# Reordering of one pipeline step on the tensor, scalar and vector engines: output projection, its transpose and the x transpose moved around the two score halves

A Trainium2 kernel in raw Bass, reviewed for correctness before it was run.

## The reference

~~~python
import numpy as np
import jax
import jax.numpy as jnp
def _softmax(x, axis=-1):
    return jax.nn.softmax(x, axis=axis)
def _gelu(x):
    return jax.nn.gelu(x, approximate=True)
def _silu(x):
    return jax.nn.silu(x)
def _sigmoid(x):
    return jax.nn.sigmoid(x)
def _layernorm(x, axis=-1, eps=1e-05):
    m = jnp.mean(x, axis=axis, keepdims=True)
    v = jnp.var(x, axis=axis, keepdims=True)
    return (x - m) / jnp.sqrt(v + eps)
def _scatter_add(tgt, idx, src, axis=0):
    return tgt.at[idx].add(src)
def _segment_sum(src, seg, n):
    return jax.ops.segment_sum(src, seg, n)
kernel_name = 'mk_hybrid_d1_jaxref_r8_847b2b'
def setup_inputs(seed: int=0):
    np.random.seed(seed)
    _w = jnp.asarray
    def _L0_attn_a_setup():
        import jax, jax.numpy as jnp
        import numpy as np
        DIM = 256
        HEADS = 16
        HEAD_DIM = DIM // HEADS
        CHUNK = 128
        B, N = (4, 256)
        def _rmsnorm(x, w, eps):
            return x * jax.lax.rsqrt(jnp.mean(x * x, axis=-1, keepdims=True) + eps) * w
        def _weight_quant(w):
            scale = 1.0 / jnp.clip(jnp.mean(jnp.abs(w)), 1e-05, None)
            q = jnp.clip(jnp.round(w * scale), -1.0, 1.0) / scale
            return w + jax.lax.stop_gradient(q - w)
        def _forward(x, qkv_w, qkv_norm_w, proj_w, proj_norm_w, norm_w, s):
            Bb, Nn, C = x.shape
            H, D, T = (HEADS, HEAD_DIM, CHUNK)
            nc = Nn // T
            eps = jnp.finfo(x.dtype).eps
            scale = D ** (-0.5)
            h = _rmsnorm(x, qkv_norm_w, eps)
            qkv = h @ _weight_quant(qkv_w).T
            qkv = qkv.reshape(Bb, Nn, 3, H, D)
            q, k, v = (qkv[:, :, 0], qkv[:, :, 1], qkv[:, :, 2])
            def chunks(t):
                return t.reshape(Bb, nc, T, H, D).transpose(1, 0, 3, 2, 4)
            qc, kc, vc = (chunks(q), chunks(k), chunks(v))
            tt = jnp.arange(T, dtype=x.dtype)
            lam_t = jnp.exp(-s[:, None] * tt)
            lam_rev = jnp.exp(-s[:, None] * (T - tt))
            diff = tt[:, None] - tt[None, :]
            mask = jnp.where(diff >= 0, jnp.exp(-s[:, None, None] * diff), 0.0)
            lam_T = jnp.exp(-s * T)[:, None, None]
            def step(S, qkv_c):
                qi, ki, vi = qkv_c
                scores = jnp.einsum('bhtd,bhsd,hts->bhts', qi, ki, mask)
                intra = jnp.einsum('bhts,bhsd->bhtd', scores, vi)
                cross = jnp.einsum('bhtd,ht,bhde->bhte', qi, lam_t, S)
                o = scale * (intra + cross)
                kv = jnp.einsum('bhtd,ht,bhte->bhde', ki, lam_rev, vi)
                return (lam_T * S + kv, o)
            S0 = jnp.zeros((Bb, H, D, D), x.dtype)
            _, outs = jax.lax.scan(step, S0, (qc, kc, vc))
            out = outs.transpose(1, 0, 3, 2, 4).reshape(Bb, Nn, C)
            out = _rmsnorm(out, norm_w, 1e-06)
            out = _rmsnorm(out, proj_norm_w, eps) @ _weight_quant(proj_w).T
            return out
        key = jax.random.key(seed)
        ks = jax.random.split(key, 3)
        x = jax.random.normal(ks[0], (B, N, DIM), jnp.float32)
        bound = float(1.0 / np.sqrt(DIM))
        qkv_w = jax.random.uniform(ks[1], (3 * DIM, DIM), jnp.float32, -bound, bound)
        proj_w = jax.random.uniform(ks[2], (DIM, DIM), jnp.float32, -bound, bound)
        return {'x': x, 'qkv_w': qkv_w, 'qkv_norm_w': jnp.ones((DIM,), jnp.float32), 'proj_w': proj_w, 'proj_norm_w': jnp.ones((DIM,), jnp.float32), 'norm_w': jnp.ones((DIM,), jnp.float32), 's': jnp.full((HEADS,), 0.02, jnp.float32)}
    _L0_attn_a_in = _L0_attn_a_setup()
    def _L0_attn_b_setup():
        import jax, jax.numpy as jnp
        import numpy as np
        H = 16
        CHUNK = 64
        EPS = 1e-05
        def _forward(x, wq, wk, wv, wo, fq1_w, fq1_b, fq2_w, fq2_b, fk1_w, fk1_b, fk2_w, fk2_b, norm_w):
            B, L, D = x.shape
            dk = D // H
            def proj(w):
                return (x @ w.T).reshape(B, L, H, dk).transpose(0, 2, 1, 3)
            q, k, v = (proj(wq), proj(wk), proj(wv))
            q = (q @ fq1_w.T + fq1_b) * (q @ fq2_w.T + fq2_b)
            k = (k @ fk1_w.T + fk1_b) * (k @ fk2_w.T + fk2_b)
            scale = dk ** (-0.5)
            n = L // CHUNK
            qc = q.reshape(B, H, n, CHUNK, dk) * scale
            kc = k.reshape(B, H, n, CHUNK, dk)
            vc = v.reshape(B, H, n, CHUNK, dk)
            kv = jnp.einsum('bhncd,bhnce->bhnde', kc, vc)
            kv = jnp.cumsum(kv, axis=2)
            kv = jnp.concatenate([jnp.zeros_like(kv[:, :, :1]), kv[:, :, :-1]], axis=2)
            inter = jnp.einsum('bhncd,bhnde->bhnce', qc, kv)
            s = jnp.einsum('bhncd,bhnmd->bhncm', qc, kc)
            mask = jnp.tril(jnp.ones((CHUNK, CHUNK), bool))
            s = jnp.where(mask, s, 0.0)
            intra = jnp.einsum('bhncm,bhnmd->bhncd', s, vc)
            o = (inter + intra).reshape(B, H, L, dk)
            o = o * jax.lax.rsqrt(jnp.mean(o * o, axis=-1, keepdims=True) + EPS) * norm_w
            o = o.transpose(0, 2, 1, 3).reshape(B, L, D)
            return o @ wo.T
        key = jax.random.key(seed)
        ks = jax.random.split(key, 16)
        B, L, D = (2, 512, 256)
        dk = D // H
        g = 2 ** (-2.5)
        def xav(k, n):
            lim = g * np.sqrt(6.0 / (2 * n))
            return jax.random.uniform(k, (n, n), jnp.float32, -lim, lim)
        return {'x': jax.random.normal(ks[0], (B, L, D), jnp.float32), 'wq': xav(ks[1], D), 'wk': xav(ks[2], D), 'wv': xav(ks[3], D), 'wo': xav(ks[4], D), 'fq1_w': xav(ks[5], dk), 'fq1_b': jnp.zeros((dk,), jnp.float32), 'fq2_w': xav(ks[6], dk), 'fq2_b': jnp.zeros((dk,), jnp.float32), 'fk1_w': xav(ks[7], dk), 'fk1_b': jnp.zeros((dk,), jnp.float32), 'fk2_w': xav(ks[8], dk), 'fk2_b': jnp.zeros((dk,), jnp.float32), 'norm_w': jnp.ones((dk,), jnp.float32)}
    _L0_attn_b_in = _L0_attn_b_setup()
    def _L0_ffn_setup():
        import jax, jax.numpy as jnp
        import numpy as np
        B, S, H, E, D, K = (2, 256, 256, 8, 256, 2)
        key = jax.random.key(seed)
        ks = jax.random.split(key, 4)
        return {'x': jax.random.normal(ks[0], (B, S, H), jnp.float32), 'router_w': jax.random.normal(ks[1], (H, E), jnp.float32) / np.sqrt(H).astype(np.float32), 'router_b': jnp.zeros((E,), jnp.float32), 'expert_w': jax.random.normal(ks[2], (E, H, D), jnp.float32) / np.sqrt(H).astype(np.float32), 'expert_b': jnp.zeros((E, D), jnp.float32), 'out_w': jax.random.normal(ks[3], (D, D), jnp.float32) / np.sqrt(D).astype(np.float32), 'out_b': jnp.zeros((D,), jnp.float32)}
    _L0_ffn_in = _L0_ffn_setup()
    _d = {'L0_attn_a_x': _L0_attn_a_in['x'], 'L0_attn_a_qkv_w': _L0_attn_a_in['qkv_w'], 'L0_attn_a_qkv_norm_w': _L0_attn_a_in['qkv_norm_w'], 'L0_attn_a_proj_w': _L0_attn_a_in['proj_w'], 'L0_attn_a_proj_norm_w': _L0_attn_a_in['proj_norm_w'], 'L0_attn_a_norm_w': _L0_attn_a_in['norm_w'], 'L0_attn_a_s': _L0_attn_a_in['s'], 'L0_attn_b_wq': _L0_attn_b_in['wq'], 'L0_attn_b_wk': _L0_attn_b_in['wk'], 'L0_attn_b_wv': _L0_attn_b_in['wv'], 'L0_attn_b_wo': _L0_attn_b_in['wo'], 'L0_attn_b_fq1_w': _L0_attn_b_in['fq1_w'], 'L0_attn_b_fq1_b': _L0_attn_b_in['fq1_b'], 'L0_attn_b_fq2_w': _L0_attn_b_in['fq2_w'], 'L0_attn_b_fq2_b': _L0_attn_b_in['fq2_b'], 'L0_attn_b_fk1_w': _L0_attn_b_in['fk1_w'], 'L0_attn_b_fk1_b': _L0_attn_b_in['fk1_b'], 'L0_attn_b_fk2_w': _L0_attn_b_in['fk2_w'], 'L0_attn_b_fk2_b': _L0_attn_b_in['fk2_b'], 'L0_attn_b_norm_w': _L0_attn_b_in['norm_w'], 'L0_ffn_router_w': _L0_ffn_in['router_w'], 'L0_ffn_router_b': _L0_ffn_in['router_b'], 'L0_ffn_expert_w': _L0_ffn_in['expert_w'], 'L0_ffn_expert_b': _L0_ffn_in['expert_b'], 'L0_ffn_out_w': _L0_ffn_in['out_w'], 'L0_ffn_out_b': _L0_ffn_in['out_b']}
    _x0 = _d['L0_attn_a_x']
    _d['L0_attn_a_x'] = jax.random.normal(jax.random.fold_in(jax.random.key(seed), 1), (1, 1024, 256), dtype=_x0.dtype)
    del _x0
    return _d
def reference(L0_attn_a_x, L0_attn_a_qkv_w, L0_attn_a_qkv_norm_w, L0_attn_a_proj_w, L0_attn_a_proj_norm_w, L0_attn_a_norm_w, L0_attn_a_s, L0_attn_b_wq, L0_attn_b_wk, L0_attn_b_wv, L0_attn_b_wo, L0_attn_b_fq1_w, L0_attn_b_fq1_b, L0_attn_b_fq2_w, L0_attn_b_fq2_b, L0_attn_b_fk1_w, L0_attn_b_fk1_b, L0_attn_b_fk2_w, L0_attn_b_fk2_b, L0_attn_b_norm_w, L0_ffn_router_w, L0_ffn_router_b, L0_ffn_expert_w, L0_ffn_expert_b, L0_ffn_out_w, L0_ffn_out_b):
    def _L0_attn_a_ref(x, qkv_w, qkv_norm_w, proj_w, proj_norm_w, norm_w, s):
        import jax, jax.numpy as jnp
        import numpy as np
        DIM = 256
        HEADS = 16
        HEAD_DIM = DIM // HEADS
        CHUNK = 128
        B, N = (4, 256)
        def _rmsnorm(x, w, eps):
            return x * jax.lax.rsqrt(jnp.mean(x * x, axis=-1, keepdims=True) + eps) * w
        def _weight_quant(w):
            scale = 1.0 / jnp.clip(jnp.mean(jnp.abs(w)), 1e-05, None)
            q = jnp.clip(jnp.round(w * scale), -1.0, 1.0) / scale
            return w + jax.lax.stop_gradient(q - w)
        def _forward(x, qkv_w, qkv_norm_w, proj_w, proj_norm_w, norm_w, s):
            Bb, Nn, C = x.shape
            H, D, T = (HEADS, HEAD_DIM, CHUNK)
            nc = Nn // T
            eps = jnp.finfo(x.dtype).eps
            scale = D ** (-0.5)
            h = _rmsnorm(x, qkv_norm_w, eps)
            qkv = h @ _weight_quant(qkv_w).T
            qkv = qkv.reshape(Bb, Nn, 3, H, D)
            q, k, v = (qkv[:, :, 0], qkv[:, :, 1], qkv[:, :, 2])
            def chunks(t):
                return t.reshape(Bb, nc, T, H, D).transpose(1, 0, 3, 2, 4)
            qc, kc, vc = (chunks(q), chunks(k), chunks(v))
            tt = jnp.arange(T, dtype=x.dtype)
            lam_t = jnp.exp(-s[:, None] * tt)
            lam_rev = jnp.exp(-s[:, None] * (T - tt))
            diff = tt[:, None] - tt[None, :]
            mask = jnp.where(diff >= 0, jnp.exp(-s[:, None, None] * diff), 0.0)
            lam_T = jnp.exp(-s * T)[:, None, None]
            def step(S, qkv_c):
                qi, ki, vi = qkv_c
                scores = jnp.einsum('bhtd,bhsd,hts->bhts', qi, ki, mask)
                intra = jnp.einsum('bhts,bhsd->bhtd', scores, vi)
                cross = jnp.einsum('bhtd,ht,bhde->bhte', qi, lam_t, S)
                o = scale * (intra + cross)
                kv = jnp.einsum('bhtd,ht,bhte->bhde', ki, lam_rev, vi)
                return (lam_T * S + kv, o)
            S0 = jnp.zeros((Bb, H, D, D), x.dtype)
            _, outs = jax.lax.scan(step, S0, (qc, kc, vc))
            out = outs.transpose(1, 0, 3, 2, 4).reshape(Bb, Nn, C)
            out = _rmsnorm(out, norm_w, 1e-06)
            out = _rmsnorm(out, proj_norm_w, eps) @ _weight_quant(proj_w).T
            return out
        return _forward(x, qkv_w, qkv_norm_w, proj_w, proj_norm_w, norm_w, s)
    def _L0_attn_b_ref(x, wq, wk, wv, wo, fq1_w, fq1_b, fq2_w, fq2_b, fk1_w, fk1_b, fk2_w, fk2_b, norm_w):
        import jax, jax.numpy as jnp
        import numpy as np
        H = 16
        CHUNK = 64
        EPS = 1e-05
        def _forward(x, wq, wk, wv, wo, fq1_w, fq1_b, fq2_w, fq2_b, fk1_w, fk1_b, fk2_w, fk2_b, norm_w):
            B, L, D = x.shape
            dk = D // H
            def proj(w):
                return (x @ w.T).reshape(B, L, H, dk).transpose(0, 2, 1, 3)
            q, k, v = (proj(wq), proj(wk), proj(wv))
            q = (q @ fq1_w.T + fq1_b) * (q @ fq2_w.T + fq2_b)
            k = (k @ fk1_w.T + fk1_b) * (k @ fk2_w.T + fk2_b)
            scale = dk ** (-0.5)
            n = L // CHUNK
            qc = q.reshape(B, H, n, CHUNK, dk) * scale
            kc = k.reshape(B, H, n, CHUNK, dk)
            vc = v.reshape(B, H, n, CHUNK, dk)
            kv = jnp.einsum('bhncd,bhnce->bhnde', kc, vc)
            kv = jnp.cumsum(kv, axis=2)
            kv = jnp.concatenate([jnp.zeros_like(kv[:, :, :1]), kv[:, :, :-1]], axis=2)
            inter = jnp.einsum('bhncd,bhnde->bhnce', qc, kv)
            s = jnp.einsum('bhncd,bhnmd->bhncm', qc, kc)
            mask = jnp.tril(jnp.ones((CHUNK, CHUNK), bool))
            s = jnp.where(mask, s, 0.0)
            intra = jnp.einsum('bhncm,bhnmd->bhncd', s, vc)
            o = (inter + intra).reshape(B, H, L, dk)
            o = o * jax.lax.rsqrt(jnp.mean(o * o, axis=-1, keepdims=True) + EPS) * norm_w
            o = o.transpose(0, 2, 1, 3).reshape(B, L, D)
            return o @ wo.T
        return _forward(x, wq, wk, wv, wo, fq1_w, fq1_b, fq2_w, fq2_b, fk1_w, fk1_b, fk2_w, fk2_b, norm_w)
    def _L0_ffn_ref(x, router_w, router_b, expert_w, expert_b, out_w, out_b):
        import jax, jax.numpy as jnp
        import numpy as np
        B, S, H, E, D, K = (2, 256, 256, 8, 256, 2)
        num_experts = expert_w.shape[0]
        router_logits = jnp.einsum('bsh,he->bse', x, router_w) + router_b
        router_probs = jax.nn.softmax(router_logits, axis=-1)
        top_k_probs, top_k_indices = jax.lax.top_k(router_probs, K)
        top_k_probs = top_k_probs / jnp.sum(top_k_probs, axis=-1, keepdims=True)
        onehot = jax.nn.one_hot(top_k_indices, num_experts, dtype=x.dtype)
        gates = jnp.einsum('bsk,bske->bse', top_k_probs, onehot)
        expert_out = jax.nn.gelu(jnp.einsum('bsh,ehd->ebsd', x, expert_w) + expert_b[:, None, None, :])
        combined = jnp.einsum('bse,ebsd->bsd', gates, expert_out)
        return jnp.einsum('bsd,df->bsf', combined, out_w) + out_b
    x = L0_attn_a_x
    x = x + _L0_attn_a_ref(_layernorm(x, axis=-1), L0_attn_a_qkv_w, L0_attn_a_qkv_norm_w, L0_attn_a_proj_w, L0_attn_a_proj_norm_w, L0_attn_a_norm_w, L0_attn_a_s)
    x = x + _L0_ffn_ref(_layernorm(x, axis=-1), L0_ffn_router_w, L0_ffn_router_b, L0_ffn_expert_w, L0_ffn_expert_b, L0_ffn_out_w, L0_ffn_out_b)
    x = x + _L0_attn_b_ref(_layernorm(x, axis=-1), L0_attn_b_wq, L0_attn_b_wk, L0_attn_b_wv, L0_attn_b_wo, L0_attn_b_fq1_w, L0_attn_b_fq1_b, L0_attn_b_fq2_w, L0_attn_b_fq2_b, L0_attn_b_fk1_w, L0_attn_b_fk1_b, L0_attn_b_fk2_w, L0_attn_b_fk2_b, L0_attn_b_norm_w)
    x = x + _L0_ffn_ref(_layernorm(x, axis=-1), L0_ffn_router_w, L0_ffn_router_b, L0_ffn_expert_w, L0_ffn_expert_b, L0_ffn_out_w, L0_ffn_out_b)
    return x
_drawn_inputs = setup_inputs
def setup_inputs(seed=0):
    import zlib
    import numpy as np
    out = dict(_drawn_inputs(seed))
    spreads = {'L0_attn_a_qkv_norm_w': (1.0, 0.2),
     'L0_attn_a_proj_norm_w': (1.0, 0.2),
     'L0_attn_a_norm_w': (1.0, 0.2),
     'L0_attn_a_s': (0.019999999552965164, 0.2),
     'L0_attn_b_fq1_b': (0.0, 0.1),
     'L0_attn_b_fq2_b': (0.0, 0.1),
     'L0_attn_b_fk1_b': (0.0, 0.1),
     'L0_attn_b_fk2_b': (0.0, 0.1),
     'L0_attn_b_norm_w': (1.0, 0.594),
     'L0_ffn_router_b': (0.0, 0.1),
     'L0_ffn_expert_b': (0.0, 0.1),
     'L0_ffn_out_b': (0.0, 0.1)}
    factors = {'L0_attn_b_fk2_w': 2.975}
    for name, (base, spread) in spreads.items():
        noise = np.random.default_rng([zlib.crc32(name.encode()), seed]).standard_normal(out[name].shape)
        drawn = base * np.exp(spread * noise) if base else spread * noise
        out[name] = jnp.asarray(drawn.astype(out[name].dtype))
    for name, factor in factors.items():
        out[name] = (out[name] * factor).astype(out[name].dtype)
    return out
~~~

## The kernel before

This version passed the check below.

Parts that the change does not touch are left out, as marked.

~~~python
from contextlib import ExitStack
import numpy as np
import concourse.bass as bass
from concourse import mybir
F32 = mybir.dt.float32
F32R = mybir.dt.float32r
U32 = mybir.dt.uint32
ALU = mybir.AluOpType
ACT = mybir.ActivationFunctionType
AX = mybir.AxisListType
P = 128
T = 1024
D = 256
KH = D // P
HEADS = 16
DH = D // HEADS
NT = T // P
E = 8
GROUPS = E * D // 512
SLOTS = HEADS
EPS32 = float(np.finfo(np.float32).eps)
LN_EPS = 1e-5
NORM_EPS = 1e-6
HEAD_EPS = 1e-5
QK_SCALE = DH ** -0.5
C_ID, C_ONE, C_CAUSAL, C_DIFF, C_BLOCK, C_TT, C_PAIR, C_IOTA, C_EVEN, C_ODD, C_SECOND, C_REV, C_END = (
    0, 128, 256, 384, 512, 640, 768, 896, 904, 905, 906, 907, 908)
S_DECAY, S_HNORM, S_ROUTER, S_S, S_END = 0, 2, 3, 19, 35
# ... lines 29 to 32 left out
def build(nc, x, cst, small, rows, wqkv, wproj, bdiag, wq, wk, wv, wo, wexp, bexp, wout, out):
    with ExitStack() as ctx:
        def sb(name, shape, dt=F32):
            return ctx.enter_context(nc.sbuf_tensor(name, shape, dt))
        def sem(name):
            return ctx.enter_context(nc.semaphore(name))
        def psum(name, shape):
            return ctx.enter_context(nc.psum_tensor(name, shape, F32))
        S = psum("S", [P, 4 * 512])
        TA = psum("TA", [P, 512])
        TF = psum("TF", [P, 512])
        EX = psum("EX", [P, 2, 512])
# ... lines 45 to 172 left out
        G_STEPS = 8
        def since(eng, s, n):
            if not isinstance(n, int) or n > 0:
                eng.wait_ge(s, n)
        def steps(eng, step, between):
            step(0, "a", None, "a", False, False)
            between()
            step(1, "a", "a", "a", True, False)
            with eng.Fori(2, NT - 1) as n:
                step(n, "a", "a", "a", True, True)
            step(NT - 1, "a", "a", "b", True, True)
            step(NT, "b", "a", "b", True, True)
            with eng.Fori(NT + 1, 2 * NT - 1) as n:
                step(n, "b", "b", "b", True, True)
            step(2 * NT - 1, "b", "b", None, True, True)
            step(2 * NT, None, "b", None, True, True)
            step(2 * NT + 1, None, None, None, False, True)
        block = ctx.enter_context(nc.Block())
        @block.sync
# ... lines 192 to 212 left out
        def _(pool):
# ... lines 214 to 220 left out
            def start(kind, n):
                since(pool, at_v, n)
                since(pool, at_u, n + 1)
                if kind == "a":
                    pool.tensor_tensor(rs_a[:], var_a[:], mhalf[:, 0:1], ALU.pow).then_inc(s_pow, 1)
                    pool.wait_ge(s_pow, n + 1)
                    pool.tensor_tensor(rs_a[:], rs_a[:], wmean[:, 0:1], ALU.mult).then_inc(at_rs, 1)
                else:
                    pool.tensor_tensor(rs_a[:], var_a[:], mhalf[:, 0:1], ALU.pow).then_inc(at_rs, 1)
            def decayed_k(n):
# ... lines 231 to 240 left out
            def norms(kind, n):
                if kind == "a":
# ... lines 243 to 245 left out
                    pool.tensor_tensor(r2m[:], r2[:, 0:1], wmean[:, 1:2], ALU.mult).then_inc(at_r2, 1)
                else:
                    since(pool, at_u2, n + 1)
                    pool.tensor_tensor(r2[:], u2[:], mhalf[:], ALU.pow).then_inc(at_r2, 1)
            def own_heads(kind, n):
                since(pool, at_state, n + 1)
                state, sbd = (state_a, sbd_a) if kind == "a" else (state_b, sbd_b)
                pool.tensor_tensor(sbd[:], state[:], c[:, C_BLOCK:C_BLOCK + P].unsqueeze(1).to_broadcast([P, KH, P]),
                                   ALU.mult).then_inc(at_sbd, 1)
# ... lines 255 to 257 left out
            def biased_x(u):
                since(pool, f_x, u)
                pool.tensor_tensor(xr[:], xc[:], rw[:, R_OUTB:R_OUTB + D], ALU.add).then_inc(f_xr, 1)
            def step(n, kind, last, front, mix, tail):
                if front:
                    start(front, n + 1)
# ... lines 264 to 273 left out
                if front == "a":
                    decayed_q(n + 1)
                if mix:
                    biased_x(n - 1)
            def between():
# ... lines 279 to 294 left out
        def _(act):
# ... lines 296 to 311 left out
                act.wait_ge(s_mean, 2)
                act.activation(tern2, wproj_f[:].rearrange("p k n -> p (k n)"), ACT.Copy,
                               scale=wscale[:, 1:2]).then_inc(s_scaled, 1)
            def hi_h(n):
                since(act, at_hT, n + 1)
                act.activation(h_hi[:], S[:, 0:D], ACT.Copy).then_inc(at_hi, 1)
            def hi_x(u):
                since(act, f_T, u + 1)
                act.activation(x_hi[:], TF[:, D:2 * D], ACT.Copy).then_inc(f_hi, 1)
            def evac_qk(kind, n):
                since(act, at_rs, n + 1)
                if kind == "a":
                    since(act, at_proj, n + 1)
                    act.activation(qk[:, 0:D], S[:, 0:D], ACT.Copy, scale=rs_a[:, 0:1]).then_inc(at_qk, 1)
                    act.activation(qk[:, D:2 * D], S[:, D:2 * D], ACT.Copy, scale=rs_a[:, 0:1]).then_inc(at_qk, 1)
            def evac_v(kind, n):
                v0 = 2 * D if kind == "a" else 4 * D
                since(act, at_projv, n + 1)
                act.activation(v[:], S[:, v0:v0 + D], ACT.Copy, scale=rs_a[:, 0:1]).then_inc(at_v, 1)
            def evac_qT(n):
                since(act, at_turned, 2 * n + 1)
                act.activation(qT[:], S[:, 1536:1536 + D].rearrange("p (k t) -> p k t", k=KH), ACT.Copy).then_inc(at_qT, 1)
            def squares(kind, n):
                since(act, at_o, n + 1)
                if kind == "a":
                    act.activation(o_sb[:], TA[:, 0:D], ACT.Copy).then_inc(at_ocopy, 1)
                    since(act, at_ocopy, n + 1)
                    act.activation(sq[:], o_sb[:], ACT.Square, accum_out=sums[:, 0:1]).then_inc(at_sq, 1)
                else:
                    act.activation(sq[:], TA[:, 0:D], ACT.Square).then_inc(at_sq, 1)
            def squares_z(n):
                    since(act, at_z1, n + 1)
                    act.activation(sq2[:], z1[:], ACT.Square, accum_out=sums[:, 1:2]).then_inc(s_sq2, 1)
            def hi_z(n):
                since(act, at_zT, n + 1)
                act.activation(z_hi[:], TA[:, 0:D], ACT.Copy).then_inc(at_zhi, 1)
            def tanh(u):
                since(act, f_d, u + 1)
                act.activation(th[:], dl[:], ACT.Tanh, scale=0.5).then_inc(f_th, 1)
            def gelu(u, g):
                since(act, f_ex, GROUPS * u + g + 1)
                act.activation(hb[:, g, :], EX[:, g % 2, :], ACT.Gelu_apprx_tanh).then_inc(f_gelu, 1)
            def hi_a(u):
                since(act, f_aT, u + 1)
                act.activation(a_hi[:], TF[:, 0:D], ACT.Copy).then_inc(f_ahi, 1)
            def step(n, kind, last, front, mix, tail):
                if last:
                    hi_z(n - 1)
                if tail:
                    gelu(n - 2, 2)
                if mix:
                    hi_x(n - 1)
                if front:
                    hi_h(n + 1)
                if tail:
                    gelu(n - 2, 3)
                if front:
                    evac_qk(front, n + 1)
                if mix:
                    tanh(n - 1)
                    gelu(n - 1, 0)
                if tail:
                    hi_a(n - 2)
                if kind:
                    squares(kind, n)
                if front:
                    evac_qT(n + 1)
                    evac_v(front, n + 1)
                if kind == "a":
                    squares_z(n)
                if mix:
                    gelu(n - 1, 1)
            def between():
                act.activation(wr_hi[:], sm[:, S_ROUTER:S_ROUTER + KH * E].rearrange("p (k e) -> p k e", k=KH), ACT.Copy)
                act.activation(pair[:], c[:, C_PAIR:C_PAIR + P], ACT.Copy)
                act.wait_ge(ld_be, 16)
                act.wait_ge(s_fill, 1)
                act.activation(be[0:2, :], be_f[:], ACT.Copy).then_inc(s_be, 1)
                act.wait_ge(ld_wout, 16)
                act.activation(wout_hi[:], wout_f[:], ACT.Copy)
                act.wait_ge(ld_b, 16 * 5)
                act.activation(wb_hi[:, :, 4 * D:5 * D], wv_f[:], ACT.Copy)
                act.wait_ge(s_fold, 1)
                act.activation(wb_hi[:, :, 0:4 * D], S[:].rearrange("p (k n) -> p k n", k=KH), ACT.Copy)
                act.wait_ge(s_wos, 1)
                act.activation(wo_hi[:], wo_s[:], ACT.Copy).then_inc(s_bhi, 1)
            act.wait_ge(ld_wproj, 16)
            second_ternary()
            hi_h(0)
            evac_qk("a", 0)
            evac_v("a", 0)
            evac_qT(0)
            act.wait_ge(ld_e, 16)
            act.activation(we_hi[:], we_f[:], ACT.Copy).then_inc(s_ehi, 1)
            steps(act, step, between)
        @block.tensor
        def _(pe):
            pe.wait_ge(ld_c, 16)
            for m in range(2):
                pe.wait_ge(s_abs, m + 1)
                pe.matmul((TA, TF)[m][:, 0:1], c[:, C_ONE:C_ONE + P], absum[:, m:m + 1], start=True, stop=True).then_inc(s_sum, 1)
            def turn_h(n):
                since(pe, at_h, n + 1)
                since(pe, at_p, 2 * n - 1)
                for k in range(KH):
                    last = pe.transpose(S[:, P * k:P * k + P], hn[:, P * k:P * k + P], ident)
                last.then_inc(at_hT, 1)
            def project(kind, n, part):
                if part == "qk":
                    since(pe, at_hi, n + 1)
                    since(pe, at_lo, n + 1)
                w_hi, w_lo, width = (wqkv_t, None, 3 * D) if kind == "a" else (wb_hi, wb_lo, 5 * D)
                passes = [(h_hi, w_hi), (h_lo, w_hi)] + ([(h_hi, w_lo)] if w_lo is not None else [])
                n0, n1, done = (0, width - D, at_proj) if part == "qk" else (width - D, width, at_projv)
                for k in range(KH):
                    for i, (h, w) in enumerate(passes):
                        for c0 in range(n0, n1, 512):
                            c1 = min(c0 + 512, n1)
                            last = pe.matmul(S[:, c0:c1], h[:, P * k:P * k + P], w[:, k, c0:c1],
                                             start=(k == 0 and i == 0), stop=(k == KH - 1 and i == len(passes) - 1))
                last.then_inc(done, 1)
            def turn_qk(n):
                since(pe, at_qk, 2 * n + 2)
                for base, m in ((1536, 0), (0, 1)):
                    for f in range(KH):
                        last = pe.transpose(S[:, base + P * f:base + P * f + P],
                                            qk[:, D * m + P * f:D * m + P * f + P], ident)
                    last.then_inc(at_turned, 1)
            def scores(n, half, u=None, last_z=False):
                if half == 0:
                    since(pe, at_qT, n + 1)
                    since(pe, at_kT, n + 1)
                    since(pe, at_v, n + 1)
                for m in range(8):
                    i, j = m // 2, 2 * half + m % 2
                    rows_j = slice(32 * j, 32 * j + 32)
                    last = pe.matmul(S[:, 512 * j + P * i:512 * j + P * i + P], kT[rows_j, i % 2, i // 2, :],
                                     qT[rows_j, i // 2, :], start=True, stop=True)
                    if m == 7:
                        last.then_inc(at_sc, 1)
                    elif u is not None:
                        expert(u, 2 + half, m)
                    if m == 3 and last_z:
                        turn_z(n - 1)
            def state_products(kind, n):
                since(pe, at_x, n)
                since(pe, at_sbd, n + 1)
                q, sbd = (qT, sbd_b) if kind == "b" else (qTl, sbd_a)
                if kind == "a":
                    since(pe, at_ql, n + 1)
                    since(pe, at_kl, n + 1)
                for f in range(KH):
                    pe.matmul(TA[:, P * f:P * f + P], q[:, f, :], sbd[:, f, :], start=(f == 0), stop=False,
                              skip_group_check=True)
                for f in range(KH):
                    lhs = qk[:, D + P * f:D + P * f + P] if kind == "b" else kl[:, P * f:P * f + P]
                    last = pe.matmul(TA[:, D + P * f:D + P * f + P], lhs, v[:, P * f:P * f + P], start=False, stop=True,
                                     skip_group_check=True)
                last.then_inc(at_kv, 1)
            def heads(n, half, u=None):
                if half == 0:
                    since(pe, at_state, n + 1)
                since(pe, at_p, 2 * n + 1 + half)
                for m in range(8):
                    j, i = 2 * half + m // 4, m % 4
                    h = head_of(j, i)
                    last = pe.matmul(TA[:, DH * h:DH * h + DH], pr[:, 4 * j + i, :], v[:, DH * h:DH * h + DH],
                                     start=False, stop=True, skip_group_check=True)
                    if m < 7 and u is not None:
                        expert(u, half, m)
                if half == 1:
                    last.then_inc(at_o, 1)
            def turn_z(n):
                since(pe, at_z2, n + 1)
                for k in range(KH):
                    last = pe.transpose(TA[:, P * k:P * k + P], z2[:, P * k:P * k + P], ident)
                last.then_inc(at_zT, 1)
            def project_out(kind, n):
                since(pe, at_zhi, n + 1)
                since(pe, at_zlo, n + 1)
                w_hi, w_lo = (wproj_t, None) if kind == "a" else (wo_hi, wo_lo)
                passes = [(z_hi, w_hi), (z_lo, w_hi)] + ([(z_hi, w_lo)] if w_lo is not None else [])
                for k in range(KH):
                    for i, (z, w) in enumerate(passes):
                        last = pe.matmul(TA[:, D:2 * D], z[:, P * k:P * k + P], w[:, k, :],
                                         start=(k == 0 and i == 0), stop=(k == KH - 1 and i == len(passes) - 1))
                last.then_inc(at_y, 1)
            def turn_x(u):
                since(pe, f_xn, u + 1)
                for k in range(KH):
                    last = pe.transpose(TF[:, D + P * k:D + P * k + P], xn[:, P * k:P * k + P], ident)
                last.then_inc(f_T, 1)
            def router(u):
                since(pe, f_hi, u + 1)
                since(pe, f_lo, u + 1)
                for k in range(KH):
                    for i, (h, w) in enumerate(((x_hi, wr_hi), (x_hi, wr_lo), (x_lo, wr_hi))):
                        last = pe.matmul(TF[:, D:D + E], h[:, P * k:P * k + P], w[:, k, :],
                                         start=(k == 0 and i == 0), stop=(k == KH - 1 and i == 2))
                last.then_inc(f_lg, 1)
            def expert(u, g, m):
                cols = slice(512 * g, 512 * g + 512)
                if m == 0:
                    since(pe, f_gelu, GROUPS * u + g - 1)
                    pe.matmul(EX[:, g % 2, :], pair[:], be[:, cols], start=True, stop=False)
                else:
                    k, i = (m - 1) // 3, (m - 1) % 3
                    h, w = ((x_hi, we_hi), (x_hi, we_lo), (x_lo, we_hi))[i]
                    last = pe.matmul(EX[:, g % 2, :], h[:, P * k:P * k + P], w[:, k, cols],
                                     start=False, stop=(m == 6))
                    if m == 6:
                        last.then_inc(f_ex, 1)
            def experts(u, g):
                for m in range(7):
                    expert(u, g, m)
            def turn_a(u, last_tile):
                since(pe, f_acc, E * u + E)
                if not last_tile:
                    since(pe, f_g, G_STEPS * (u + 1) + 1)
                for k in range(KH):
                    last = pe.transpose(TF[:, P * k:P * k + P], acc[:, 1, P * k:P * k + P], ident)
                last.then_inc(f_aT, 1)
            def mix_out(u):
                since(pe, f_ahi, u + 1)
                since(pe, f_alo, u + 1)
                for k in range(KH):
                    for i, (h, w) in enumerate(((a_hi, wout_hi), (a_hi, wout_lo), (a_lo, wout_hi))):
                        last = pe.matmul(TF[:, 0:D], h[:, P * k:P * k + P], w[:, k, :],
                                         start=(k == 0 and i == 0), stop=(k == KH - 1 and i == 2))
                last.then_inc(f_y, 1)
            def step(n, kind, last, front, mix, tail):
                if kind:
                    scores(n, 0, n - 2 if tail else None, last is not None)
                elif tail:
                    if last:
                        turn_z(n - 1)
                    experts(n - 2, 2)
                if last:
                    project_out(last, n - 1)
                if kind:
                    scores(n, 1, n - 2 if tail else None)
                elif tail:
                    experts(n - 2, 3)
                if mix:
                    turn_x(n - 1)
                if front:
                    turn_h(n + 1)
                if kind:
                    state_products(kind, n)
                if front:
                    project(front, n + 1, "qk")
                if mix:
                    router(n - 1)
                if kind:
                    heads(n, 0, n - 1 if mix else None)
                elif mix:
                    experts(n - 1, 0)
                if tail:
                    turn_a(n - 2, not mix)
                if kind:
                    heads(n, 1, n - 1 if mix else None)
                elif mix:
                    experts(n - 1, 1)
                if front:
                    turn_qk(n + 1)
                    project(front, n + 1, "v")
                if tail:
                    mix_out(n - 2)
            def between():
                pe.wait_ge(ld_b, 16 * 5)
                since(pe, at_qT, 2)
                since(pe, at_v, 2)
                since(pe, at_kT, 2)
                for k in range(KH):
                    for m, w in enumerate((wq_n, wk_n, wq_n, wk_n)):
                        for f in range(KH):
                            last = pe.matmul(S[:, 1024 * k + D * m + P * f:1024 * k + D * m + P * f + P],
                                             w[:, f, P * k:P * k + P], bd[:, m, :], start=True, stop=True)
                last.then_inc(s_fold, 1)
                pe.wait_ge(s_blo, 1)
                pe.wait_ge(s_bhi, 1)
                pe.wait_ge(s_elo, 2)
                pe.wait_ge(s_be, 2)
            pe.wait_ge(s_tern, 1)
            turn_h(0)
            project("a", 0, "qk")
            project("a", 0, "v")
            turn_qk(0)
            pe.wait_ge(s_tern, 2)
            steps(pe, step, between)
        @block.vector
        def _(dve):
            dve.wait_ge(ld_sm, 16)
            dve.tensor_scalar(neg_s[:], sm[:, S_S:S_S + HEADS], -1.0, None, ALU.mult).then_inc(s_neg, 1)
            dve.tensor_scalar(neg_sf[:], sm[:, S_DECAY:S_DECAY + KH], -1.0, None, ALU.mult).then_inc(s_neg, 1)
            def mean_magnitude(m, loaded, w, count):
                dve.wait_ge(loaded, 16)
                dve.tensor_reduce(absum[:, m:m + 1], w[:].rearrange("p k n -> p (k n)"), AX.X, ALU.add,
                                  apply_absolute_value=True).then_inc(s_abs, 1)
                dve.wait_ge(s_sum, m + 1)
# ... lines 612 to 615 left out
            def ternary(m, src, width, dst):
                dve.wait_ge(s_scaled, m + 1)
                dve.tensor_scalar(tern_lt[:, 0:width], src, -0.5, None, ALU.is_lt).then_inc(s_lt, 1)
                dve.wait_ge(s_lt, 2 * m + 2)
                dve.scalar_tensor_tensor(out=dst, in0=src, scalar=0.5, in1=tern_lt[:, 0:width], op0=ALU.is_gt,
                                         op1=ALU.subtract).then_inc(s_tern, 1)
            def tile_of(kind, n):
                src, slot = (xs, n) if kind == "a" else (xf, n - NT)
                return src[:, slot, :] if isinstance(slot, int) else src[:, bass.ds(slot, 1), :]
            def prep(kind, n):
                xt = tile_of(kind, n)
# ... lines 627 to 631 left out
                if kind == "a":
# ... lines 633 to 635 left out
                    dve.scalar_tensor_tensor(out=hn[:], in0=xt, scalar=mv_a[:, 0:1], in1=rw[:, R_QKVN:R_QKVN + D],
                                             op0=ALU.subtract, op1=ALU.mult).then_inc(at_h, 1)
                else:
                    dve.tensor_scalar(var_a[:], mv_a[:, 1:2], LN_EPS, None, ALU.add).then_inc(at_u, 1)
                    since(dve, at_hT, n)
                    dve.tensor_scalar(hn[:], xt, mv_a[:, 0:1], None, ALU.subtract).then_inc(at_h, 1)
            def lo_h(n):
                since(dve, at_hi, n + 1)
# ... lines 644 to 653 left out
            def even_odd_k(n):
                since(dve, at_turned, 2 * n + 2)
                dve.tensor_tensor(kT[:].rearrange("p e k t -> p e (k t)"),
                                  S[:, 0:D].unsqueeze(1).to_broadcast([P, 2, D]),
                                  c[:, C_EVEN:C_EVEN + 2].unsqueeze(2).to_broadcast([P, 2, D]),
                                  ALU.mult).then_inc(at_kT, 1)
            def mask(kind, n, half):
                if True:
                    since(dve, at_sc, 2 * n + 1 + half)
                    m = (decay[:, 8 * half:8 * half + 8, :] if kind == "a" else
                         causal.unsqueeze(1).to_broadcast([P, 8, P]))
                    dve.tensor_tensor(pr[:, 8 * half:8 * half + 8, :],
                                      S[:, 1024 * half:1024 * half + 1024].rearrange("p (s t) -> p s t", t=P), m,
                                      ALU.mult).then_inc(at_p, 1)
            def outputs(kind, n):
                if kind == "a":
                    since(dve, at_ocopy, n + 1)
                    dve.tensor_tensor(z2[:], o_sb[:], norm2[:], ALU.mult).then_inc(at_z2, 1)
                    dve.tensor_tensor(z1[:], o_sb[:], rw[:, R_NORM:R_NORM + D], ALU.mult).then_inc(at_z1, 1)
                else:
                    since(dve, at_sq, n + 1)
                    dve.tensor_reduce(u2[:], sq[:].rearrange("p (h d) -> p h d", d=DH), AX.X, ALU.add).then_inc(at_u1, 1)
# ... lines 676 to 678 left out
            def output_scales(kind, n):
                if kind == "a":
# ... lines 681 to 685 left out
                    dve.scalar_tensor_tensor(out=u2[:, 0:1], in0=sums[:, 1:2], scalar=1.0 / D, in1=u1[:],
                                             op0=ALU.mult, op1=ALU.add).then_inc(at_u2, 1)
                else:
                    since(dve, at_r2, n + 1)
                    dve.tensor_tensor(z2[:].rearrange("p (h d) -> p h d", d=DH),
                                      TA[:, 0:D].rearrange("p (h d) -> p h d", d=DH),
                                      r2[:].unsqueeze(2).to_broadcast([P, HEADS, DH]), ALU.mult).then_inc(at_z2, 1)
            def add_state(kind, n):
                since(dve, at_sbd, n + 1)
                since(dve, at_kv, n + 1)
                if kind == "a":
# ... lines 697 to 700 left out
                    last.then_inc(at_state, 1)
                else:
                    dve.tensor_tensor(state_b[:], state_b[:], TA[:, D:2 * D].rearrange("p (f t) -> p f t", f=KH),
                                      ALU.add).then_inc(at_state, 1)
            def lo_z(n):
                since(dve, at_zhi, n + 1)
                dve.tensor_tensor(z_lo[:], TA[:, 0:D], z_hi[:].bitcast(F32), ALU.subtract).then_inc(at_zlo, 1)
            def residual_a(kind, n):
                xt = tile_of(kind, n)
                since(dve, f_xr, n)
                since(dve, at_y, n + 1)
                if kind == "a":
                    since(dve, at_r2, n + 1)
                    dve.scalar_tensor_tensor(out=xc[:], in0=TA[:, D:2 * D], scalar=r2m[:, 0:1], in1=xt,
                                             op0=ALU.mult, op1=ALU.add).then_inc(at_x, 1)
                else:
                    dve.tensor_tensor(xc[:], TA[:, D:2 * D], xt, ALU.add).then_inc(at_x, 1)
            def stats_x(u):
                since(dve, at_x, u + 1)
                dve.bn_stats(st_f[:], xc[:]).then_inc(f_st, 1)
# ... lines 721 to 723 left out
                since(dve, f_mv, u + 1)
                dve.tensor_scalar(var_f[:], mv_f[:, 1:2], LN_EPS, None, ALU.add).then_inc(f_u, 1)
            def norm_x(u):
                since(dve, f_T, u)
                since(dve, f_rs, u + 1)
                dve.tensor_scalar(xn[:], xc[:], mv_f[:, 0:1], rs_f[:, 0:1], ALU.subtract, ALU.mult).then_inc(f_xn, 1)
            def lo_x(u):
                since(dve, f_hi, u + 1)
                dve.tensor_tensor(x_lo[:], TF[:, D:2 * D], x_hi[:].bitcast(F32), ALU.subtract).then_inc(f_lo, 1)
            def choose(u):
                since(dve, f_lg, u + 1)
                dve.tensor_tensor(lg[:], TF[:, D:D + E], rw[:, R_RB:R_RB + E], ALU.add).then_inc(f_g, 1)
                since(dve, f_g, G_STEPS * u + 1)
                dve.sem_inc(passed, 1)
                dve.max(m8[:], lg[:]).then_inc(f_g, 1)
                since(dve, f_g, G_STEPS * u + 2)
                dve.tensor_tensor(dl[:], m8[:, 0:1], m8[:, 1:2], ALU.subtract).then_inc(f_d, 1)
                dve.max_index(ix[:], m8[:], lg[:]).then_inc(f_g, 1)
                since(dve, f_g, G_STEPS * u + 3)
                dve.tensor_copy(ixf[:], ix[:, 0:2]).then_inc(f_g, 1)
                since(dve, f_th, u + 1)
                dve.tensor_scalar(g12[:, 0:1], th[:], 0.5, 0.5, ALU.mult, ALU.add)
                dve.tensor_scalar(g12[:, 1:2], th[:], -0.5, 0.5, ALU.mult, ALU.add).then_inc(f_g, 1)
                since(dve, f_g, G_STEPS * u + 5)
                for i in range(2):
                    dve.tensor_scalar(oh[:, i, :], c[:, C_IOTA:C_IOTA + E], ixf[:, i:i + 1], g12[:, i:i + 1],
                                      ALU.is_equal, ALU.mult).then_inc(f_g, 1)
                since(dve, f_g, G_STEPS * u + 7)
                dve.tensor_tensor(gates[:], oh[:, 0, :], oh[:, 1, :], ALU.add).then_inc(f_g, 1)
                since(dve, f_g, G_STEPS * u + 8)
            def combine(u, g):
                since(dve, f_gelu, GROUPS * u + g + 1)
                for e in (2 * g, 2 * g + 1):
                    h = hb[:, g, D * (e % 2):D * (e % 2) + D]
                    if e == 0:
                        since(dve, f_aT, u)
                        dve.tensor_scalar(acc[:, 0, :], h, gates[:, 0:1], None, ALU.mult).then_inc(f_acc, 1)
                    else:
                        since(dve, f_acc, E * u + e)
                        dve.scalar_tensor_tensor(out=acc[:, e % 2, :], in0=h, scalar=gates[:, e:e + 1],
                                                 in1=acc[:, (e + 1) % 2, :], op0=ALU.mult, op1=ALU.add).then_inc(f_acc, 1)
            def lo_a(u):
                since(dve, f_ahi, u + 1)
                dve.tensor_tensor(a_lo[:], TF[:, 0:D], a_hi[:].bitcast(F32), ALU.subtract).then_inc(f_alo, 1)
            def residual_f(u):
                xt = xf[:, u, :] if isinstance(u, int) else xf[:, bass.ds(u, 1), :]
                since(dve, f_xr, u + 1)
                since(dve, f_y, u + 1)
                dve.tensor_tensor(xt, TF[:, 0:D], xr[:], ALU.add).then_inc(f_x, 1)
            def step(n, kind, last, front, mix, tail):
                if front:
                    prep(front, n + 1)
                if last:
                    lo_z(n - 1)
                    residual_a(last, n - 1)
                    stats_x(n - 1)
                if kind:
                    mask(kind, n, 0)
                if last:
                    norm_x(n - 1)
                if tail:
                    combine(n - 2, 2)
                if mix:
                    lo_x(n - 1)
                if front:
                    lo_h(n + 1)
                if kind:
                    add_state(kind, n)
                    mask(kind, n, 1)
                if tail:
                    combine(n - 2, 3)
                if front == "b":
                    features(n + 1)
                if mix:
                    choose(n - 1)
                    combine(n - 1, 0)
                if tail:
                    lo_a(n - 2)
                if kind:
                    outputs(kind, n)
                if front:
                    even_odd_k(n + 1)
                if kind:
                    output_scales(kind, n)
                if mix:
                    combine(n - 1, 1)
                if tail:
                    residual_f(n - 2)
            def between():
                dve.wait_ge(s_ehi, 1)
                dve.tensor_tensor(we_lo[:, 0, :], we_f[:, 0, :], we_hi[:, 0, :].bitcast(F32),
                                  ALU.subtract).then_inc(s_elo, 1)
                dve.wait_ge(ld_b, 16 * 5)
                dve.tensor_scalar(wo_s[:], wo_f[:], sm[:, S_HNORM:S_HNORM + 1], None, ALU.mult).then_inc(s_wos, 1)
                dve.wait_ge(s_be, 1)
                dve.scalar_tensor_tensor(out=be[0:2, :], in0=be[0:2, :].bitcast(F32),
                                         scalar=c[0:2, C_SECOND:C_SECOND + 1], in1=be_f[:], op0=ALU.mult,
                                         op1=ALU.add).then_inc(s_be, 1)
                dve.wait_ge(s_bhi, 1)
                dve.tensor_tensor(wr_lo[:], sm[:, S_ROUTER:S_ROUTER + KH * E].rearrange("p (k e) -> p k e", k=KH),
                                  wr_hi[:].bitcast(F32), ALU.subtract)
                dve.tensor_tensor(wout_lo[:], wout_f[:], wout_hi[:].bitcast(F32), ALU.subtract)
                dve.tensor_tensor(wb_lo[:, :, 4 * D:5 * D], wv_f[:], wb_hi[:, :, 4 * D:5 * D].bitcast(F32),
                                  ALU.subtract)
                dve.tensor_tensor(wb_lo[:, :, 0:4 * D], S[:].rearrange("p (k n) -> p k n", k=KH),
                                  wb_hi[:, :, 0:4 * D].bitcast(F32), ALU.subtract)
                dve.wait_ge(s_wos, 1)
                dve.tensor_tensor(wo_lo[:], wo_s[:], wo_hi[:].bitcast(F32), ALU.subtract).then_inc(s_blo, 1)
                dve.wait_ge(ld_rows, 16)
            mean_magnitude(0, ld_wqkv, wqkv_f, 3 * D * D)
            dve.wait_ge(ld_x0, 16)
            dve.wait_ge(ld_norms, 16)
            prep("a", 0)
            ternary(0, tern_tmp, KH * 3 * D, wqkv_t[:].rearrange("p k n -> p (k n)"))
            mean_magnitude(1, ld_wproj, wproj_f, D * D)
            lo_h(0)
            ternary(1, tern2, KH * D, wproj_t[:].rearrange("p k n -> p (k n)"))
            even_odd_k(0)
            dve.wait_ge(s_exp, 1)
# ... lines 843 to 850 left out
def constants():
    p, t = np.arange(P)[:, None], np.arange(P)[None, :]
    a = np.zeros((P, C_END), np.float32)
    a[:, C_ID:C_ID + P] = p == t
# ... lines 855 to 866 left out
def kernel(**inputs):
# ... lines 868 to 870 left out
    A, B, F = "L0_attn_a_", "L0_attn_b_", "L0_ffn_"
    small = np.zeros((P, S_END), np.float32)
    small[:, S_DECAY:S_DECAY + KH] = np.repeat(a[A + "s"], DH).reshape(KH, P).T
    small[:, S_HNORM] = np.tile(a[B + "norm_w"], P // DH)
    small[:, S_ROUTER:S_S] = halves(a[F + "router_w"]).reshape(P, KH * E)
    small[:, S_S:S_END] = a[A + "s"]
    rows = np.concatenate([
        a[A + "qkv_norm_w"], a[A + "norm_w"], a[A + "proj_norm_w"],
        np.tile(a[B + "fq1_b"], HEADS), np.tile(a[B + "fk1_b"], HEADS),
        np.tile(a[B + "fq2_b"], HEADS), np.tile(a[B + "fk2_b"], HEADS),
        a[F + "out_b"], a[F + "router_b"]])[None, :]
    bdiag = np.zeros((P, 4, P), np.float32)
    for m, name in enumerate(("fq1_w", "fk1_w", "fq2_w", "fk2_w")):
# ... lines 884 to 893 left out
    arrays = {f"in_{k}": np.ascontiguousarray(w) for k, w in arrays.items()}
    nc = bacc.Bacc("TRN2", target_bir_lowering=False, num_devices=1)
    args = [nc.dram_tensor(k, w.shape, mybir.dt.from_np(w.dtype), kind="ExternalInput").ap() for k, w in arrays.items()]
    args.append(nc.dram_tensor("out_0", (1, T, D), F32, kind="ExternalOutput").ap())
# ... lines 898 to 901 left out
~~~

## The change

The change reshuffles a software-pipelined step so that the tensor engine waits less on the scalar and vector engines. The transpose of the previous tile's normalised output now sits between the two halves of the scores, and its projection runs inside the second half, after five score matmuls, so that the hi/lo split of z is hidden behind scores and expert matmuls. `turn_x` moves behind `turn_h` and `state_products`. The scalar and vector queues are reordered to match: `mask(kind, n, 0)` comes before the residual, `hi_x` after `gelu(n - 2, 3)`, and `lo_x` after `add_state`.

~~~diff
--- before.py
+++ after.py
@@ -358,14 +358,14 @@
                 if last:
                     hi_z(n - 1)
                 if tail:
                     gelu(n - 2, 2)
-                if mix:
-                    hi_x(n - 1)
                 if front:
                     hi_h(n + 1)
                 if tail:
                     gelu(n - 2, 3)
+                if mix:
+                    hi_x(n - 1)
                 if front:
                     evac_qk(front, n + 1)
                 if mix:
                     tanh(n - 1)
@@ -436,9 +436,9 @@
                     for f in range(KH):
                         last = pe.transpose(S[:, base + P * f:base + P * f + P],
                                             qk[:, D * m + P * f:D * m + P * f + P], ident)
                     last.then_inc(at_turned, 1)
-            def scores(n, half, u=None, last_z=False):
+            def scores(n, half, u=None, last=None):
                 if half == 0:
                     since(pe, at_qT, n + 1)
                     since(pe, at_kT, n + 1)
                     since(pe, at_v, n + 1)
@@ -450,10 +450,10 @@
                     if m == 7:
                         last.then_inc(at_sc, 1)
                     elif u is not None:
                         expert(u, 2 + half, m)
-                    if m == 3 and last_z:
-                        turn_z(n - 1)
+                    if m == 4 and last:
+                        project_out(last, n - 1)
             def state_products(kind, n):
                 since(pe, at_x, n)
                 since(pe, at_sbd, n + 1)
                 q, sbd = (qT, sbd_b) if kind == "b" else (qTl, sbd_a)
@@ -540,25 +540,25 @@
                                          start=(k == 0 and i == 0), stop=(k == KH - 1 and i == 2))
                 last.then_inc(f_y, 1)
             def step(n, kind, last, front, mix, tail):
                 if kind:
-                    scores(n, 0, n - 2 if tail else None, last is not None)
+                    scores(n, 0, n - 2 if tail else None)
                 elif tail:
-                    if last:
-                        turn_z(n - 1)
                     experts(n - 2, 2)
                 if last:
-                    project_out(last, n - 1)
-                if kind:
-                    scores(n, 1, n - 2 if tail else None)
+                    turn_z(n - 1)
+                if kind:
+                    scores(n, 1, n - 2 if tail else None, last)
                 elif tail:
                     experts(n - 2, 3)
+                if last and not kind:
+                    project_out(last, n - 1)
+                if front:
+                    turn_h(n + 1)
+                if kind:
+                    state_products(kind, n)
                 if mix:
                     turn_x(n - 1)
-                if front:
-                    turn_h(n + 1)
-                if kind:
-                    state_products(kind, n)
                 if front:
                     project(front, n + 1, "qk")
                 if mix:
                     router(n - 1)
@@ -774,22 +774,24 @@
                 if front:
                     prep(front, n + 1)
                 if last:
                     lo_z(n - 1)
+                if kind:
+                    mask(kind, n, 0)
+                if last:
                     residual_a(last, n - 1)
                     stats_x(n - 1)
-                if kind:
-                    mask(kind, n, 0)
+                if tail:
+                    combine(n - 2, 2)
                 if last:
                     norm_x(n - 1)
-                if tail:
-                    combine(n - 2, 2)
+                if front:
+                    lo_h(n + 1)
+                if kind:
+                    add_state(kind, n)
                 if mix:
                     lo_x(n - 1)
-                if front:
-                    lo_h(n + 1)
-                if kind:
-                    add_state(kind, n)
+                if kind:
                     mask(kind, n, 1)
                 if tail:
                     combine(n - 2, 3)
                 if front == "b":
~~~

## The check

The check is the build for the chip, then a run in the instruction-level simulator with its race detector on. The run must end, and the outputs must be finite and agree with the reference within bounds. The ways it can end:

A. it passes
B. a data race: two accesses to the same memory (SBUF, PSUM or DRAM) that nothing orders, a PSUM bank conflict among them
C. a semaphore race: a wait that different increments can meet, or an increment or clear that is not ordered with a wait and can change what the wait sees
D. deadlock or hang: instructions wait on each other for ever, whether the build finds the cycle, the simulator stops, or the run times out
E. NaN or inf turns up in an output or on the way
F. wrong values: finite, but they differ from the reference by more than the check allows
G. a read of memory that was never written or still holds another tile's data, or an access out of bounds
H. the build refuses the kernel: no space, an operand or instruction that the hardware rules do not allow, or a check of the builder such as low-precision accumulation
I. the chip stops the program with an error

## The review, before the run

**Least trusted place: `scores`.** The flag parameter was renamed from `last_z` to `last`, but the loop body still assigns `last = pe.matmul(S[:, 512 * j + P * i:...` on every m. When `if m == 4 and last:` is tested, `last` is the m = 4 matmul instruction, not the argument. It is truthy on every call, whatever the caller passed. Three things follow.

- `project_out` runs in half 0 as well as half 1, and also when the caller passed nothing.
- `project_out(last, n - 1)` receives an instruction as `kind`. `kind == "a"` is false, so `(wo_hi, wo_lo)` and three passes are used even for "a" tiles.
- `at_y` rises twice per step that has a `kind`, where `residual_a` expects one increment per tile.

**Step 0, PE.** `scores(0, 0)` reaches m = 4 and calls `project_out(inst, -1)`.
- `since(pe, at_zhi, n + 1)` has the integer 0, so no wait is emitted; `at_zlo` is the same.
- The matmuls read `z_hi`, `z_lo`, `wo_hi` and `wo_lo`. None is written yet in the code shown: `wo_hi` and `wo_lo` are filled in `between()`, and z only in step 1.
- They put NaN in `TA[:, D:2 * D]`, and half 1 does it again, leaving `at_y` = 2.
- No engine reads that NaN. `state_products` starts with `start=(f == 0)`, which clears the written-bits of the whole bank (the Trainium skill, "PSUM — Partial Sum Buffer"). Its `start=False` matmuls then overwrite both halves of TA.
- If the simulator objects to the unwritten read or to a NaN inside an instruction, it stops here. Otherwise step 0 and `between()` complete.

**Step 1, kind "a", last "a".** PE runs `scores(1, 0)`. Its waits `at_qT`, `at_kT`, `at_v` ≥ 2 are met by step 0's front. After m = 4 it calls `project_out(inst, 0)`, which waits for `at_zhi` ≥ 1.
- ACT: `hi_z(0)` is the first thing in the step and waits for `at_zT` ≥ 1.
- PE: `at_zT` is raised only by `turn_z(0)`, which now follows `scores(n, 0, ...)` in PE program order.
- DVE: `lo_z(0)` waits for `at_zhi` ≥ 1 and stops too.

PE waits on ACT, and ACT waits on a later PE instruction. `at_zhi` has no other producer in the code shown. The cycle is unconditional. `residual_a` is never reached, so the surplus on `at_y` does no harm before that.

**The intended order, had the name not collided:**
- z chain: `turn_z(n-1)`, `hi_z`, `lo_z`, then the projection in half 1. ACT and DVE take z early in the step, so no cycle. Safe.
- TA bank: the projection waits on `at_zhi` and `at_zlo`, so the reads of `TA[:, 0:D]` are finished. `state_products` waits on `at_x` ≥ n, after `residual_a` has read the bank. Safe.
- S bank 0: `turn_h(n+1)` waits on `at_p` ≥ 2n+1, raised by `mask(kind, n, 0)`, which moved earlier on DVE. Half 1 writes banks 2 and 3. Safe.
- `turn_x` after `state_products`: `norm_x` precedes `add_state` on DVE and waits for neither `at_kv` nor `turn_x` of the same tile. Safe.
- `hi_x` after `gelu(n - 2, 3)`: that gelu needs expert group 3 from half 1, which precedes `turn_x`. `lo_x` after `add_state` needs `at_kv`, issued before `turn_x`. Safe.
- Expert group 3's first matmul waits for `gelu(u, 1)`, done in the previous step. Safe.
- Drain steps with `kind` None: `if last and not kind` uses the real string, and `turn_z` precedes it. Safe.

**Build.** Shapes and dtypes of the stray projection equal those of the normal "b" path. So a refusal is unlikely.

**Races.** The early PE reads of `wo_hi` and `wo_lo` are ordered before their writers through `s_fold`. Those of z are ordered through `at_zT`.

The remaining doubt is whether the unwritten operands in step 0 are reported before the cycle in step 1.

Chances: A 2%, B 2%, C 2%, D 47%, E 24%, F 2%, G 19%, H 1%, I 1%.
Forecast: D

## The result

The version read memory that it had not written, or went out of bounds.

~~~text
RuntimeError: Attempt to read data for sbuf tensor z_hi (id: 76) accessed memory that's uninitialized
~~~

## The repair

A later version passed the same check. Against the failing version:

~~~diff
--- before.py
+++ after.py
@@ -431,34 +431,34 @@
                                              start=(k == 0 and i == 0), stop=(k == KH - 1 and i == len(passes) - 1))
                 last.then_inc(done, 1)
             def turn_qk(n):
                 since(pe, at_qk, 2 * n + 2)
                 for base, m in ((1536, 0), (0, 1)):
                     for f in range(KH):
                         last = pe.transpose(S[:, base + P * f:base + P * f + P],
                                             qk[:, D * m + P * f:D * m + P * f + P], ident)
                     last.then_inc(at_turned, 1)
-            def scores(n, half, u=None, last=None):
+            def scores(n, half, u=None, before=None):
                 if half == 0:
                     since(pe, at_qT, n + 1)
                     since(pe, at_kT, n + 1)
                     since(pe, at_v, n + 1)
                 for m in range(8):
                     i, j = m // 2, 2 * half + m % 2
                     rows_j = slice(32 * j, 32 * j + 32)
                     last = pe.matmul(S[:, 512 * j + P * i:512 * j + P * i + P], kT[rows_j, i % 2, i // 2, :],
                                      qT[rows_j, i // 2, :], start=True, stop=True)
                     if m == 7:
                         last.then_inc(at_sc, 1)
                     elif u is not None:
                         expert(u, 2 + half, m)
-                    if m == 4 and last:
-                        project_out(last, n - 1)
+                    if m == 4 and before:
+                        project_out(before, n - 1)
             def state_products(kind, n):
                 since(pe, at_x, n)
                 since(pe, at_sbd, n + 1)
                 q, sbd = (qT, sbd_b) if kind == "b" else (qTl, sbd_a)
                 if kind == "a":
                     since(pe, at_ql, n + 1)
                     since(pe, at_kl, n + 1)
                 for f in range(KH):
                     pe.matmul(TA[:, P * f:P * f + P], q[:, f, :], sbd[:, f, :], start=(f == 0), stop=False,
~~~

## Which parts matter

Each of these was run through the same check:

- only the part of the repair at lines 440 to 440 (from `def scores(n, half, u=None, last=None):`) of the failing version: read memory that it had not written, or went out of bounds, as before

## Why

**The fault.** In the failing version `scores` has a parameter called `last`, but its loop body also assigns that name: `last = pe.matmul(S[:, 512 * j + P * i:...`. Python keeps one binding, so by the time the loop reaches

`if m == 4 and last:`
`    project_out(last, n - 1)`

`last` holds the matmul just issued for m = 4. Whatever the caller passed is gone. The instruction object is truthy, so the call happens in both halves and in every step with a `kind`. It even happens where the caller passed nothing.

**The order of events.** The PE preamble does not call `scores`. The first call comes from `step(0, "a", None, "a", False, False)`, which runs `scores(0, 0, None)`.

1. At m = 4 it calls `project_out(<instruction>, -1)`.
2. Inside, `since(pe, at_zhi, n + 1)` becomes `since(pe, at_zhi, 0)`. `since` emits a wait only `if not isinstance(n, int) or n > 0`, so nothing is waited for. `at_zlo` goes the same way.
3. `kind == "a"` is false for an instruction, so `w_hi, w_lo` are `wo_hi, wo_lo`. In either branch the first pass takes `z_hi` for the operand `z[:, P * k:P * k + P]`.
4. The only writer of `z_hi` in the printed code is ACT's `hi_z`. It is first called under `if last:` in step 1, as `hi_z(0)`, and it waits for `at_zT` ≥ 1. `turn_z(0)` raises that in PE's step 1, later in PE order than this matmul.

So the first stray matmul reads `z_hi` before any write, which is what the tool reports. The message does not print a trip. Step 0, half 0 follows from the code, because in step 1 the same call would first wait for `at_zhi` ≥ 1.

**What lay behind it (not run).** Had the read been let through, step 1 could not finish. On PE, in code order, `scores(1, 0)` contains a stray `project_out` that waits for `at_zhi` ≥ 1, and `turn_z(0)` follows it. On ACT, `hi_z(0)` waits for `at_zT` ≥ 1 and then raises `at_zhi`. PE would wait for ACT, and ACT for a PE instruction behind PE's own wait.

**The repair.** Three lines change: the signature becomes `before=None`, and the test and the call become `if m == 4 and before:` and `project_out(before, n - 1)`. The loop no longer overwrites the argument. In step 0 `before` is `None`, so nothing is projected. Half 0 never receives it. In half 1 the string "a" or "b" arrives, so the right weights are chosen and the waits have real counts. This cures the cause: the read no longer takes place, and the step 1 cycle goes with it.

The signature line alone was run and fails as before, which fits: the test further down in the loop still reads the loop's `last`. The lines that do the work are the test and the call, and they need the new parameter in order to have a name to read. Those two lines without the signature were not run; in the code shown `before` has no other definition.

The callers pass the value by position and need no edit. The reordering on ACT and DVE and the move of `turn_z`, `turn_x` and `state_products` are untouched in the version that passes, so they are not at fault.

## On a chip

By the code it would do harm: the step 0 read would take whatever `z_hi` held, into a bank that `state_products` then restarts, but step 1 would hang on the `at_zhi`/`at_zT` cycle. The Trainium skill's "Debugging Trainium Hangs" lists unsatisfiable semaphore waits as a cause of kernel hangs; no chip run is shown.

## The review in hindsight

The review named the cause exactly: the loop's `last` overwrites the parameter, `project_out` runs in step 0 with n − 1 = −1, no wait is emitted and `z_hi` is unwritten. It then chose D, with G at 19%.

The conditional itself held; what went wrong is the choice it left open: "If the simulator objects to the unwritten read or to a NaN inside an instruction, it stops here. Otherwise step 0 and `between()` complete." The earlier event was left open and the later, certain cycle was given the most weight. The remark "No engine reads that NaN" supported this, but it concerns the result in TA. The refused act was the matmul's own read of `z_hi`, which happens whether or not anyone uses the product.

Its own trace put that read in step 0 and the cycle in step 1, and the question was the first failure. The simulator refused the unwritten operand itself, so the 24% for NaN, E, also belonged with G.

## What to carry to other kernels

When a helper gains or renames a parameter, look for every assignment to that name inside its body: a name assigned in the loop, such as `last`, silently replaces the argument and can make an optional branch unconditional. Then evaluate the branch at the first trip, where n − 1 is negative and a guarded wait such as `since` emits nothing. When a trace finds two faults, ask first whether the check reports the earlier one, since then the later one is not reached; here the simulator refused an unwritten operand at the read, although by the code its product would have been discarded.
